# Rank phase: query projection issued earlier and split into two column parts, per-block follow-up work moved to earlier units, per-step semaphores trimmed

A Trainium2 kernel in raw Bass, reviewed for correctness before it was run.

## The reference

~~~python
import numpy as np
import jax
import jax.numpy as jnp
def _softmax(x, axis=-1):
    return jax.nn.softmax(x, axis=axis)
def _gelu(x):
    return jax.nn.gelu(x, approximate=True)
def _silu(x):
    return jax.nn.silu(x)
def _sigmoid(x):
    return jax.nn.sigmoid(x)
def _layernorm(x, axis=-1, eps=1e-05):
    m = jnp.mean(x, axis=axis, keepdims=True)
    v = jnp.var(x, axis=axis, keepdims=True)
    return (x - m) / jnp.sqrt(v + eps)
def _scatter_add(tgt, idx, src, axis=0):
    return tgt.at[idx].add(src)
def _segment_sum(src, seg, n):
    return jax.ops.segment_sum(src, seg, n)
kernel_name = 'mk_adj_resnorm_d1_adj_r2_8183cb'
def setup_inputs(seed: int=0):
    np.random.seed(seed)
    _w = jnp.asarray
    def _rec_inputs():
        import jax
        import jax.numpy as jnp
        _gk = jax.random.key(seed)
        x = -0.0005207 + 1.001 * jax.random.normal(jax.random.fold_in(_gk, 1), (4096, 128), jnp.float32)
        _w = (1.0 + jnp.arange(4096, dtype=jnp.float32)) ** (-0.5)
        _w = _w / _w.mean()
        _pij = jnp.clip(0.000976562 * _w[:, None] * _w[None, :], 0.0, 1.0)
        _a = jax.random.uniform(jax.random.fold_in(_gk, 2), (4096, 4096)) < _pij
        _a = jnp.logical_or(_a, jnp.eye(4096, dtype=bool))
        _af = _a.astype(jnp.float32)
        _af = _af * jax.random.uniform(jax.random.fold_in(_gk, 3), (4096, 4096), jnp.float32, 0.05, 1)
        adj = _af
        return (x, adj)
    x, adj = _rec_inputs()
    def _L0_gnn_setup():
        import jax, jax.numpy as jnp
        import numpy as np
        D_IN = 128
        D_ATTN = 64
        STEPS = 2
        TOP_P = 0.9
        TAU = 1.0
        LN_EPS = 1e-05
        N_NODES = 4096
        def _top_p_attention(X, W1, W2, W3):
            q = X @ W1.T @ W2.T
            k = X @ W3.T
            logits = q @ k.T / TAU
            probs = jax.nn.softmax(logits, axis=-1)
            idx = jnp.argsort(-probs, axis=-1)
            sp = jnp.take_along_axis(probs, idx, axis=-1)
            cs = jnp.cumsum(sp, axis=-1)
            keep_sorted = cs - sp < TOP_P
            rows = jnp.arange(probs.shape[0])[:, None]
            mask = jnp.zeros(probs.shape, dtype=bool).at[rows, idx].set(keep_sorted)
            A = probs * mask
            return A / jnp.maximum(A.sum(-1, keepdims=True), 1e-12)
        key = jax.random.key(seed)
        ks = jax.random.split(key, 8)
        N, d, da, steps = (N_NODES, D_IN, D_ATTN, STEPS)
        X = jax.random.normal(ks[0], (N, d), dtype=jnp.float32)
        S = jax.random.uniform(ks[1], (N, N), dtype=jnp.float32)
        W1 = jax.random.normal(ks[2], (da, d), dtype=jnp.float32) / np.sqrt(d)
        W2 = jax.random.normal(ks[3], (da, da), dtype=jnp.float32) / np.sqrt(da)
        W3 = jax.random.normal(ks[4], (da, d), dtype=jnp.float32) / np.sqrt(d)
        U1 = jax.random.normal(ks[5], (steps, d, d), dtype=jnp.float32) / np.sqrt(d)
        U2 = jax.random.normal(ks[6], (steps, d, d), dtype=jnp.float32) / np.sqrt(d)
        ln_g = jnp.ones((d,), dtype=jnp.float32)
        ln_b = jnp.zeros((d,), dtype=jnp.float32)
        return {'X': X, 'S': S, 'W1': W1, 'W2': W2, 'W3': W3, 'U1': U1, 'U2': U2, 'ln_g': ln_g, 'ln_b': ln_b}
    _L0_gnn_all = _L0_gnn_setup()
    _L0_gnn_in = {k: v for k, v in _L0_gnn_all.items() if k in ('W1', 'W2', 'W3', 'U1', 'U2', 'ln_g', 'ln_b')}
    del _L0_gnn_all
    return {'x': x, 'adj': adj, 'L0_gnn_W1': _L0_gnn_in['W1'], 'L0_gnn_W2': _L0_gnn_in['W2'], 'L0_gnn_W3': _L0_gnn_in['W3'], 'L0_gnn_U1': _L0_gnn_in['U1'], 'L0_gnn_U2': _L0_gnn_in['U2'], 'L0_gnn_ln_g': _L0_gnn_in['ln_g'], 'L0_gnn_ln_b': _L0_gnn_in['ln_b']}
def reference(x, adj, L0_gnn_W1, L0_gnn_W2, L0_gnn_W3, L0_gnn_U1, L0_gnn_U2, L0_gnn_ln_g, L0_gnn_ln_b):
    import jax
    import jax.numpy as jnp
    def _L0_gnn_ref(X, S, W1, W2, W3, U1, U2, ln_g, ln_b):
        import jax, jax.numpy as jnp
        import numpy as np
        D_IN = 128
        D_ATTN = 64
        STEPS = 2
        TOP_P = 0.9
        TAU = 1.0
        LN_EPS = 1e-05
        N_NODES = 4096
        def _top_p_attention(X, W1, W2, W3):
            q = X @ W1.T @ W2.T
            k = X @ W3.T
            logits = q @ k.T / TAU
            probs = jax.nn.softmax(logits, axis=-1)
            idx = jnp.argsort(-probs, axis=-1)
            sp = jnp.take_along_axis(probs, idx, axis=-1)
            cs = jnp.cumsum(sp, axis=-1)
            keep_sorted = cs - sp < TOP_P
            rows = jnp.arange(probs.shape[0])[:, None]
            mask = jnp.zeros(probs.shape, dtype=bool).at[rows, idx].set(keep_sorted)
            A = probs * mask
            return A / jnp.maximum(A.sum(-1, keepdims=True), 1e-12)
        N = X.shape[0]
        R = S + jnp.eye(N, dtype=X.dtype)
        R = R / R.sum(-1, keepdims=True)
        Z = jnp.zeros_like(X)
        Xf = X
        Xa = X
        for n in range(STEPS):
            A = _top_p_attention(Xa, W1, W2, W3)
            Xf = R @ Xf
            Xa = A @ Xa
            Z = Z + Xf @ U1[n].T + Xa @ U2[n].T
        h = X + Z
        mu = h.mean(-1, keepdims=True)
        var = jnp.mean((h - mu) ** 2, axis=-1, keepdims=True)
        return (h - mu) / jnp.sqrt(var + LN_EPS) * ln_g + ln_b
    x = _layernorm(x + _L0_gnn_ref(x, adj, L0_gnn_W1, L0_gnn_W2, L0_gnn_W3, L0_gnn_U1, L0_gnn_U2, L0_gnn_ln_g, L0_gnn_ln_b), axis=-1)
    return x
_drawn_inputs = setup_inputs
def setup_inputs(seed=0):
    import zlib
    import numpy as np
    out = dict(_drawn_inputs(seed))
    spreads = {'L0_gnn_ln_g': (1.0, 0.2), 'L0_gnn_ln_b': (0.0, 0.1)}
    factors = {}
    for name, (base, spread) in spreads.items():
        noise = np.random.default_rng([zlib.crc32(name.encode()), seed]).standard_normal(out[name].shape)
        drawn = base * np.exp(spread * noise) if base else spread * noise
        out[name] = jnp.asarray(drawn.astype(out[name].dtype))
    for name, factor in factors.items():
        out[name] = (out[name] * factor).astype(out[name].dtype)
    return out
~~~

## The kernel before

This version passed the check below.

Parts that the change does not touch are left out, as marked.

~~~python
import math
from contextlib import ExitStack
import concourse.bass as bass
from concourse import mybir
FP32 = mybir.dt.float32
FP32R = mybir.dt.float32r
BF16 = mybir.dt.bfloat16
INT32 = mybir.dt.int32
ALU = mybir.AluOpType
ACT = mybir.ActivationFunctionType
AX = mybir.AxisListType
def gnn_kernel(
    nc: bass.Bass,
    x: bass.AP,
    xT: bass.AP,
    adj: bass.AP,
    adjT: bass.AP,
    w1: bass.AP,
    w2T: bass.AP,
    w3T: bass.AP,
    u1T: bass.AP,
    u2T: bass.AP,
# ... lines 23 to 25 left out
):
    N, D = x.shape
    DA = w1.shape[0]
    STEPS = u1T.shape[1]
    P = 128
    T = N // P
    BI = adjT.shape[3]
    NB = N // BI
    TB = BI // P
    JT = N // P
    UNIT = 1024
    NU = N // UNIT
    UB = TB * NU
    MU = JT // 2
    CHUNK = 256
    CU = UNIT // CHUNK
    NC8 = NU * CU * 8
    TOP = 64
    ROUNDS = TOP // 8
    SORTS = 2 * ROUNDS
    NS = SORTS // (NU * CU)
    JQ = JT // 4
    assert JT == 2 * UB
    TOP_P = 0.9
    LN_EPS = 1e-5
    SPAN = 10.75
    assert (1 - TOP_P) / N > 2.0 ** -15.5
    FIRST = 10
    FINE = 23
    FLOOR = -20.0
    NONE = 1 << 20
    LOWEST = -1e30
    ctx = ExitStack()
    with ctx:
        def sb(name, shape, dt=FP32):
            return ctx.enter_context(nc.sbuf_tensor(name, shape, dt))
        def pb(name, shape, dt=FP32):
            return ctx.enter_context(nc.psum_tensor(name, shape, dt))
        def sem(name):
            return ctx.enter_context(nc.semaphore(name))
        xa_dram = nc.dram_tensor("xa_dram", [N, D], FP32, kind="Internal").ap()
        list_dram = [nc.dram_tensor(f"list_dram{s}", [N + P, 2], INT32, kind="Internal").ap() for s in range(STEPS)]
        cut_dram = [nc.dram_tensor(f"cut_dram{s}", [N, 1], FP32, kind="Internal").ap() for s in range(STEPS)]
        norm_dram = [nc.dram_tensor(f"norm_dram{s}", [P * T, 1], FP32, kind="Internal").ap() for s in range(STEPS)]
# ... lines 70 to 160 left out
        power = sb("power", [P, TB])
        rowexp = adj_in[:].rearrange("p h a b -> p h (a b)")
        rest = ebuf[:, 0:N // UNIT, :].rearrange("p a b -> p (a b)")
        psL = [pb(f"psL{b}", [P, UNIT]) for b in range(3)]
        psO = pb("psO", [P, BI])
        psT = pb("psT", [P, TB, D])
        psQ = psT[:].rearrange("p t d -> p (t d)")
        psS = psQ
        loaded = sem("loaded")
        ready = sem("ready")
        pool_c = sem("pool_c")
        met = sem("met")
        w_ps, w_sb, z_sb = sem("w_ps"), sem("w_sb"), sem("z_sb")
        chain_v = sem("chain_v")
        sorted_v = sem("sorted_v")
        chain_a = sem("chain_a")
        wiped = sem("wiped")
        stored = sem("stored")
        def step_sems(s):
            names = ["k_ps", "k_act", "k_dve"]
            for phase in ("r", "m"):
                names += [f"{phase}_{name}" for name in (
                    "q_ps", "q_hi", "q_lo",
                    "l_ps", "exp_done",
                    "o_sb", "n_ps", "y_sb",
                    "yt_ps", "yt_sb", "z_ps", "z_add")]
            names += ["umax", "adj_used", "nat_used"]
            names += ["st_rel", "st_prob", "st_half", "st_ehalf", "st_hard", "st_before", "st_place"]
            names += ["listed", "cut_out", "counted"]
            names += ["h_gid", "h_x", "h_ref", "h_xt", "h_xts", "h_q", "h_qhi", "h_qlo", "h_l", "h_exp",
                      "h_flag", "h_flags", "h_mid", "h_log", "h_cut", "h_norm", "h_out", "h_done"]
            names += ["norm_in", "cut_in", "cut_used", "masked", "mixed", "xa_out", "var_sb", "rstd_sb", "res_sb"]
            signals = {name: sem(f"{name}{s}") for name in names}
            for name in ("adj_in", "nat_in"):
                signals[name] = [sem(f"{name}{s}_{k}") for k in range(2)]
            return signals
        S = [step_sems(s) for s in range(STEPS)]
        block = ctx.enter_context(nc.Block())
        LOADS = 10
        def cols(i, w=BI):
            return bass.ds(i * w, w)
        def buffer(k, units):
            return 1 if k == units - 1 and units % 3 == 1 else k % 3
        def user_before(k, units):
            before = [b for b in range(-units, k) if buffer(b % units, units) == buffer(k, units)]
            return before[-1]
        def slot(k, units):
            return k * units // 16
        def features(s):
            return xn if s == 0 else xa
        def flows(s):
            return xn if s == 0 else xf
        @block.sync
        def _(sp):
            for dst, src in ((xn[:], x.rearrange("(t p) d -> p t d", p=P)), (xaT[:], xT), (w1_sb[:], w1),
                             (w2T_sb[:], w2T), (wk[:, 0:DA], w3T), (wk[:, DA:P], w3T), (u_sb[:, 0], u1T),
                             (u_sb[:, 1], u2T), (gain[:], ln_g), (shift[:], ln_b)):
                sp.dma_start(dst, src).then_inc(loaded, 16)
# ... lines 219 to 221 left out
            for s in range(STEPS):
                g = S[s]
                def rank_loads(i, first):
                    for r in range(4):
                        if not (first and r < 2):
                            sp.wait_ge(g["adj_used"], i * 4 + r - 1)
                        sp.dma_start(adj_in[:, r % 2], adjT[i, :, r * JQ:(r + 1) * JQ, :]).then_inc(g["adj_in"][r % 2], 16)
                rank_loads(0, True)
                with sp.Fori(1, NB) as i:
                    rank_loads(i, False)
                sp.wait_ge(g["h_done"], 1)
                sp.dma_start(norm[:], norm_dram[s].rearrange("(p t) o -> p (t o)", p=P)).then_inc(g["norm_in"], 16)
                def mix_loads(i, first):
                    if not first:
                        sp.wait_ge(g["cut_used"], i)
                    rows = cut_dram[s].rearrange("n o -> o n")[:, bass.ds(i * BI, BI)]
                    sp.dma_start(cutA[DA:DA + 1, :], rows).then_inc(g["cut_in"], 16)
                    sp.dma_start(cutA[DA + 1:DA + 2, :], rows).then_inc(g["cut_in"], 16)
                    sp.dma_start(cutB[DA + 1:DA + 2, :], rows).then_inc(g["cut_in"], 16)
                def mix_store(i):
                    if s < STEPS - 1:
                        sp.wait_ge(g["m_y_sb"], i + 1)
                        sp.dma_start(xa_dram[bass.ds(i * BI, BI), :].rearrange("(t p) d -> p t d", p=P),
                                     xa[:, bass.ds(i * TB, TB), :]).then_inc(g["xa_out"], 16)
                    else:
                        sp.wait_ge(g["res_sb"], i + 1)
                        sp.dma_start(out[bass.ds(i * BI, BI), :].rearrange("(t p) d -> p t d", p=P),
                                     t1[:]).then_inc(stored, 16)
# ... lines 250 to 258 left out
        def _(pool):
# ... lines 260 to 281 left out
            for s in range(STEPS):
                g = S[s]
                source = x if s == 0 else xa_dram
                if s == 0:
                    pool.wait_ge(wiped, 16 * STEPS)
                for i in range(NB):
                    pool.wait_ge(g["st_place"], i + 1)
                    rows = slice(i * TB, (i + 1) * TB)
                    with nc.allow_non_contiguous_dma(reason="cuts go out in row order"):
# ... lines 291 to 300 left out
                if s > 0:
                    pool.wait_ge(S[s - 1]["xa_out"], 16 * NB)
                pool.wait_ge(g["cut_out"], 32 * NB)
                pool.wait_ge(g["counted"], 1)
# ... lines 305 to 336 left out
                if s == STEPS - 1:
                    with pool.Fori(0, NB) as i:
                        for ln in range(2):
                            pool.wait_ge(g["var_sb"], i * 2 + ln + 1)
                            nc.gpsimd.tensor_tensor(rstd[:], var[:], power[:], ALU.pow).then_inc(g["rstd_sb"], 1)
        @block.tensor
        def _(pe):
            pe.wait_ge(loaded, 16 * LOADS)
            nc.tensor.matmul(psQ[:, 0:DA], w1_sb[:], w2T_sb[:], start=True, stop=True).then_inc(w_ps, 1)
            pe.wait_ge(w_sb, 1)
            pe.wait_ge(ready, 2)
            for s in range(STEPS):
                g = S[s]
                xs, fs = features(s), flows(s)
                if s > 0:
                    pe.wait_ge(S[s - 1]["m_z_add"], NB)
                nc.tensor.matmul(psQ, wk[:], xaT[:, 0:BI], start=True, stop=True).then_inc(g["k_ps"], 1)
                with pe.Fori(1, NB) as i:
                    pe.wait_ge(g["k_dve"], i)
                    nc.tensor.matmul(psQ, wk[:], xaT[:, cols(i)], start=True, stop=True).then_inc(g["k_ps"], 1)
                pe.wait_ge(g["k_dve"], NB)
                def finish_transpose(ph, i):
                    pe.wait_ge(g[f"{ph}_o_sb"], i + 1)
                    for t in range(TB):
                        last = nc.tensor.transpose(psT[:, t, :], oT[:, t * P:(t + 1) * P], ident[:])
                    last.then_inc(g[f"{ph}_n_ps"], 1)
                def finish_back(ph, i):
                    pe.wait_ge(g[f"{ph}_y_sb"], i + 1)
                    for t in range(TB):
                        last = nc.tensor.transpose(psT[:, t, :], yn[:, t, :], ident[:])
                    last.then_inc(g[f"{ph}_yt_ps"], 1)
                def finish_u(ph, i):
                    pe.wait_ge(g[f"{ph}_yt_sb"], i + 1)
                    for t in range(TB):
                        last = nc.tensor.matmul(psT[:, t, :], yT[:, t * P:(t + 1) * P],
                                                u_sb[:, 0 if ph == "r" else 1, s, :], start=True, stop=True)
                    last.then_inc(g[f"{ph}_z_ps"], 1)
                def rank_q(i):
                    nc.tensor.matmul(psQ, wq[:], xaT[:, cols(i)], start=True, stop=True).then_inc(g["r_q_ps"], 1)
                def rank_block(i, prev, more):
                    def adj_part(j):
                        r = j // JQ
                        if j % JQ == 0:
                            pe.wait_ge(g["adj_in"][r % 2], (i * 2 + r // 2) * 16 + 16)
                        last = nc.tensor.matmul(psO[:], fs[:, j, :], adj_in[:, r % 2, j % JQ, :],
                                                start=(j == 0), stop=(j == JT - 1))
                        if j % JQ == JQ - 1:
                            last.then_inc(g["adj_used"], 1)
                    pe.wait_ge(g["r_q_lo"], i + 1)
                    for t in range(TB):
                        for u in range(NU):
                            k = t * NU + u
                            if not (prev is None and user_before(k, UB) < 0):
                                pe.wait_ge(g["r_exp_done"], i * UB + user_before(k, UB) + 1)
                            for hb in range(2):
                                c = (u * 2 + hb) * BI
                                o = psL[buffer(k, UB)][:, hb * BI:(hb + 1) * BI]
                                nc.tensor.matmul(o, qA[:, t * P:(t + 1) * P], kA[:, c:c + BI], start=True, stop=False)
                                last = nc.tensor.matmul(o, qB[0:DA, t * P:(t + 1) * P], kB[0:DA, c:c + BI],
                                                        start=False, stop=True)
                            last.then_inc(g["r_l_ps"], 1)
                            if k == 1:
                                if prev is not None:
                                    pe.wait_ge(g["r_o_sb"], i)
                                adj_part(0)
                                adj_part(1)
                            if k > 0:
                                adj_part(2 * k)
                                adj_part(2 * k + 1)
                            if k == UB - 1 and more:
                                if prev is not None:
                                    pe.wait_ge(g["st_place"], prev + 1)
                                rank_q(i + 1)
                            if prev is not None:
                                if k == slot(2, UB):
                                    finish_transpose("r", prev)
                                if k == slot(7, UB):
                                    finish_back("r", prev)
                                if k == slot(10, UB):
                                    finish_u("r", prev)
                                if k == slot(14, UB):
                                    pe.wait_ge(g["r_z_add"], prev + 1)
                                    ranks(prev)
                def ranks(i):
                    pe.wait_ge(g["st_hard"], i + 1)
                    nc.tensor.matmul(psS[:, 0:TB], before[:], hard[:], start=True, stop=True)
                    nc.tensor.matmul(psS[:, TB:2 * TB], ones[:], hard[:], start=True, stop=True).then_inc(g["st_before"], 1)
                rank_q(0)
                rank_block(0, None, True)
                with pe.Fori(1, NB - 1) as i:
                    rank_block(i, i - 1, True)
                rank_block(NB - 1, NB - 2, False)
                pe.wait_ge(g["st_place"], NB - 1)
                finish_transpose("r", NB - 1)
                finish_back("r", NB - 1)
                finish_u("r", NB - 1)
# ... lines 433 to 436 left out
                def prepare(n):
                    pe.wait_ge(g["h_x"], n * 32 + 32)
                    nc.tensor.transpose(psT[:, 0, :], xg[:], ident[:]).then_inc(g["h_xt"], 1)
                    pe.wait_ge(g["h_xts"], n + 1)
                    nc.tensor.matmul(psQ[:, 0:P], wq[:], oT[:, 0:P], start=True, stop=True).then_inc(g["h_q"], 1)
                    pe.wait_ge(g["h_qlo"], n + 1)
                    for u in range(NU):
                        if u >= 3:
                            pe.wait_ge(g["h_exp"], n * NU + u - 2)
                        for hb in range(2):
# ... lines 447 to 449 left out
                            last = nc.tensor.matmul(o, qB[0:DA, 0:P], kB[0:DA, cc:cc + BI], start=False, stop=True)
                        last.then_inc(g["h_l"], 1)
                    pe.wait_ge(g["h_exp"], n * NU + NU)
                prepare(0)
# ... lines 454 to 458 left out
                def mix_q(i):
                    nc.tensor.matmul(psQ, wq[:], xaT[:, cols(i)], start=True, stop=True).then_inc(g["m_q_ps"], 1)
                def mix_block(i, prev, more):
                    def logits(u):
                        if not (prev is None and u < 2):
                            pe.wait_ge(g["m_exp_done"], i * MU + u - 1)
                        for hb in range(2):
# ... lines 466 to 468 left out
                            last = nc.tensor.matmul(o, kB[:, j * P:(j + 1) * P], qB[:], start=False, stop=True)
                        last.then_inc(g["m_l_ps"], 1)
                    def weigh(u):
                        pe.wait_ge(g["masked"], i * MU + u + 1)
                        if u == 0 and prev is not None:
                            pe.wait_ge(g["m_o_sb"], i)
                        for hb in range(2):
                            j = 2 * u + hb
                            last = nc.tensor.matmul(psO[:], xs[:, j, :], ekept[:, u % 2, hb * BI:(hb + 1) * BI],
                                                    start=(j == 0), stop=(j == JT - 1))
                        last.then_inc(g["mixed"], 1)
                    pe.wait_ge(g["m_q_lo"], i + 1)
                    LAG = 2
                    for u in range(MU):
# ... lines 483 to 485 left out
                        if prev is not None:
# ... lines 487 to 490 left out
                            if u == slot(9, MU):
                                finish_u("m", prev)
                            if u == slot(14, MU):
                                pe.wait_ge(g["m_z_add"], prev + 1)
                    if more:
                        mix_q(i + 1)
                    for u in range(MU - LAG, MU):
# ... lines 498 to 502 left out
                mix_block(NB - 1, NB - 2, False)
                finish_transpose("m", NB - 1)
                finish_back("m", NB - 1)
                finish_u("m", NB - 1)
        @block.scalar
        def _(act):
            act.wait_ge(w_ps, 1)
            nc.scalar.copy(wq[:, 0:DA], psQ[:, 0:DA])
            nc.scalar.copy(wq[:, DA:P], psQ[:, 0:DA]).then_inc(w_sb, 1)
            for s in range(STEPS):
                g = S[s]
                with act.Fori(0, NB) as i:
                    act.wait_ge(g["k_ps"], i + 1)
                    nc.scalar.copy(kA[:, cols(i)], psQ)
                    nc.scalar.copy(kB[0:DA, cols(i)], psQ[0:DA, :]).then_inc(g["k_act"], 1)
                def q_hi(ps, sb_, i):
                    act.wait_ge(ps, i + 1)
                    nc.scalar.copy(qA[:], psQ).then_inc(sb_, 1)
                def o_copy(ph, i):
                    if ph == "r":
                        act.wait_ge(g["adj_used"], i * 4 + 4)
                    else:
                        act.wait_ge(g["mixed"], i * MU + MU)
                    nc.scalar.copy(oT[:], psO[:]).then_inc(g[f"{ph}_o_sb"], 1)
                def y_copy(ph, i):
                    act.wait_ge(g[f"{ph}_yt_ps"], i + 1)
                    src = psT[:, :, :].rearrange("p t d -> p (t d)")
                    if ph == "m" and s < STEPS - 1:
                        nc.scalar.copy(xaT[:, cols(i)], src)
                    nc.scalar.copy(yT[:], src).then_inc(g[f"{ph}_yt_sb"], 1)
                def stats_prob(i):
                    act.wait_ge(g["st_rel"], i + 1)
                    nc.scalar.activation(ue[:], ud[:], ACT.Exp)
                    nc.scalar.activation(prob[:], rel[:], ACT.Exp).then_inc(g["st_prob"], 1)
                def stats_half(i):
                    act.wait_ge(g["st_half"], i + 1)
                    nc.scalar.activation(ehalf[:], half[:], ACT.Exp).then_inc(g["st_ehalf"], 1)
                def nat_load(i, k):
                    rows = adj[bass.ds(i * BI + (k // NU) * P, P), (k % NU) * UNIT:(k % NU + 1) * UNIT]
                    act.dma_start(nat_in[:, k % 2], rows).then_inc(g["nat_in"][k % 2], 16)
                def rank_block(i, prev, more):
                    for t in range(TB):
                        for u in range(NU):
                            k = t * NU + u
                            act.wait_ge(g["umax"], i * UB + k + 1)
                            ps = psL[buffer(k, UB)]
                            nc.scalar.activation(ps[:], ps[:], ACT.Exp, bias=umax[:, bass.ds(i * UB + k, 1)],
                                                 scale=1.0, accum_out=usum[:, bass.ds(i * UB + k, 1)]).then_inc(g["r_exp_done"], 1)
                            if s == 0:
                                act.wait_ge(g["nat_in"][k % 2], (i * (UB // 2) + k // 2) * 16 + 16)
                                nc.scalar.activation(nat_in[:, k % 2, :], nat_in[:, k % 2, :], ACT.Copy,
                                                     accum_out=rsum[:, bass.ds(i * UB + k, 1)]).then_inc(g["nat_used"], 1)
                                if k < UB - 2 or more:
                                    act.wait_ge(g["nat_used"], i * UB + k + 1)
                                    nat_load(i + (k + 2) // UB, (k + 2) % UB)
                            if k == UB - 3 and more:
                                q_hi(g["r_q_ps"], g["r_q_hi"], i + 1)
                            if k == UB - 2:
                                o_copy("r", i)
                            if prev is not None:
                                if k == slot(4, UB):
                                    stats_prob(prev)
                                if k == slot(8, UB):
                                    y_copy("r", prev)
                                if k == slot(12, UB):
                                    stats_half(prev)
                if s == 0:
                    nat_load(0, 0)
                    nat_load(0, 1)
                q_hi(g["r_q_ps"], g["r_q_hi"], 0)
                rank_block(0, None, True)
                with act.Fori(1, NB - 1) as i:
                    rank_block(i, i - 1, True)
                rank_block(NB - 1, NB - 2, False)
                stats_prob(NB - 1)
                y_copy("r", NB - 1)
                stats_half(NB - 1)
                act.wait_ge(g["counted"], 1)
                tiles = act.value_load(count[0:1, 0:1], min_val=1, max_val=T)
                def prepare(n):
                    act.wait_ge(g["h_xt"], n + 1)
                    nc.scalar.copy(oT[:, 0:P], psT[:, 0, :]).then_inc(g["h_xts"], 1)
                    act.wait_ge(g["h_q"], n + 1)
                    nc.scalar.copy(qA[:, 0:P], psQ[:, 0:P]).then_inc(g["h_qhi"], 1)
                    act.wait_ge(g["h_x"], n * 32 + 32)
                    turn = n % 2
                    for u in range(NU):
                        act.wait_ge(g["h_l"], n * NU + u + 1)
                        nc.scalar.activation(rowexp[:, bass.ds(turn, 1), u * UNIT:(u + 1) * UNIT].rearrange("p o a -> p (o a)"),
                                             psL[u % 3][:], ACT.Exp, bias=href[:], scale=1.0,
                                             accum_out=hsum[:, bass.ds(turn, 1), u]).then_inc(g["h_exp"], 1)
                prepare(0)
                with act.Fori(0, tiles) as c:
                    prepare(c + 1)
                    act.wait_ge(g["h_mid"], c + 1)
                    act.wait_ge(g["h_ref"], c + 1)
                    nc.scalar.activation(hlog[:], hmid[:], ACT.Ln).then_inc(g["h_log"], 1)
                    act.wait_ge(g["h_log"], c + 1)
                    nc.scalar.activation(hcut[:], hlog[:], ACT.Identity, bias=href_out[:], scale=-1.0).then_inc(g["h_cut"], 1)
                def mix_block(i, prev, more):
                    for u in range(MU):
                        act.wait_ge(g["m_l_ps"], i * MU + u + 1)
                        if not (prev is None and u < 2):
                            act.wait_ge(g["masked"], i * MU + u - 1)
                        nc.scalar.activation(eraw[:, u % 2, :], psL[u % 2][:], ACT.Exp).then_inc(g["m_exp_done"], 1)
                        if prev is not None and u == slot(7, MU):
# ... lines 609 to 619 left out
        def _(dve):
# ... lines 621 to 637 left out
            v.tensor_copy(z[:], xn[:])
            v.memset(cutB[DA:DA + 1, :], 0.0)
            v.memset(oT[:, 0:1], 1.0)
            v.memset(restart[:], 1.0)
            v.memset(t1[:], 1.0)
            link(v.memset(base[:], 0.0))
            v.memset(restart[:, :, 0:1], 0.0)
            link(v.tensor_copy(kB[DA:DA + 2, :].rearrange("p (b c) -> p b c", c=BI),
                               t1[DA:DA + 2, :, :].rearrange("p t d -> p (t d)").unsqueeze(1).to_broadcast([2, NB, BI])))
            for s in range(STEPS):
                g = S[s]
                with dve.Fori(0, NB) as i:
                    dve.wait_ge(g["k_act"], i + 1)
                    v.tensor_tensor(kA[DA:P, cols(i)], psQ[DA:P, :], kA[DA:P, cols(i)].bitcast(FP32),
                                    ALU.subtract).then_inc(g["k_dve"], 1)
                def bc(ap, n):
                    return ap.unsqueeze(2).to_broadcast([P, TB, n])
                def q_lo(hi, lo, i):
                    dve.wait_ge(hi, i + 1)
                    v.tensor_tensor(qB[0:DA, :], psQ[0:DA, :], qA[0:DA, :].bitcast(FP32), ALU.subtract).then_inc(lo, 1)
                def z_add(ph, i):
                    dve.wait_ge(g[f"{ph}_z_ps"], i + 1)
                    zb = z[:, bass.ds(i * TB, TB), :]
                    v.tensor_tensor(zb, psT[:], zb, ALU.add).then_inc(g[f"{ph}_z_add"], 1)
                def flow_y(i):
                    rb = rinv[:, bass.ds(i * TB, TB)]
                    if s == 0:
                        dve.wait_ge(g["nat_used"], (i + 1) * UB)
                    dve.wait_ge(g["r_n_ps"], i + 1)
                    link(v.tensor_tensor(t2[:], psT[:], flows(s)[:, bass.ds(i * TB, TB), :], ALU.add))
                    if s == 0:
                        link(v.tensor_reduce(s4[:], rsum[:, bass.ds(i * TB * NU, TB * NU)].rearrange("p (t u) -> p t u", u=NU),
                                             AX.X, ALU.add))
                        link(v.tensor_scalar(s4[:], s4[:], 1.0, None, ALU.add))
                        link(v.reciprocal(rb, s4[:]))
                    link(v.tensor_tensor(yn[:], t2[:], bc(rb, D), ALU.mult))
                    if s < STEPS - 1:
                        link(v.tensor_copy(xf[:, bass.ds(i * TB, TB), :], yn[:]))
                    dve.sem_inc(g["r_y_sb"], 1)
                def stats_rel(i):
                    link(v.tensor_copy(mx[:], top[:, :, 0]))
                    v.tensor_tensor(rel[:], top[:], bc(mx[:], TOP), ALU.subtract)
                    v.scalar_tensor_tensor(out=ud[:].rearrange("p (t u) -> p t u", u=NU),
                                           in0=umax[:, bass.ds(i * UB, UB)].rearrange("p (t u) -> p t u", u=NU),
                                           scalar=-1.0, in1=bc(mx[:], NU), op0=ALU.mult, op1=ALU.subtract)
                    link(v.tensor_tensor(c8r[:], c8[:], mx[:], ALU.subtract))
                    dve.sem_inc(g["st_rel"], 1)
                def stats_cut(i):
                    dve.wait_ge(g["st_prob"], i + 1)
                    link(v.scalar_tensor_tensor(out=ue[:], in0=usum[:, bass.ds(i * UB, UB)], scalar=TOP_P, in1=ue[:],
# ... lines 688 to 692 left out
                    link(v.tensor_tensor(keep[:], cum[:], bc(target[:], TOP), ALU.is_lt))
                def stats_bounds(i):
                    v.tensor_copy(hard[:], keep[:, :, TOP - 1])
                    link(v.tensor_tensor(cum[:], rel[:], keep[:], ALU.mult))
# ... lines 697 to 699 left out
                    link(v.tensor_scalar(under[:], under[:], FLOOR, None, ALU.max))
                def stats_kept(i):
                    link(v.tensor_tensor(keep[:], rel[:], bc(low[:], TOP), ALU.is_ge))
                    v.tensor_tensor(s4[:], c8r[:], low[:], ALU.is_ge)
# ... lines 704 to 739 left out
                def rank_block(i, prev, more):
# ... lines 741 to 743 left out
                    for t in range(TB):
                        for u in range(NU):
                            k = t * NU + u
                            arrived(g["r_l_ps"], i * UB + k + 1)
                            for c in range(CU):
                                at = (u * CU + c) * 8
                                last = v.max(cand[:, t % 2, at:at + 8], psL[buffer(k, UB)][:, c * CHUNK:(c + 1) * CHUNK])
                                if c == CU - 1:
                                    linked[0] += 1
                                    last.then_inc(chain_v, 1)
                                if prev is not None or t > 0:
                                    for n in range(NS):
                                        sort_step((t - 1) % TB, (u * CU + c) * NS + n)
                            dve.wait_ge(chain_v, linked[0])
                            at = u * CU * 8
                            v.tensor_reduce(umax[:, bass.ds(i * UB + k, 1)],
                                            cand[:, t % 2, at:at + CU * 8].rearrange("p (c e) -> p c e", e=8)[:, :, 0],
                                            AX.X, ALU.max, negate=True).then_inc(g["umax"], 1)
                            if u == NU - 1:
                                sort_over()
                            if prev is not None:
                                if k == NU - 1:
                                    stats_rel(prev)
                                if k == slot(5, UB):
                                    flow_y(prev)
                                if k == slot(8, UB):
                                    stats_cut(prev)
                                if k == slot(9, UB):
                                    stats_bounds(prev)
                                if k == slot(10, UB):
                                    stats_kept(prev)
                                if k == slot(12, UB):
                                    z_add("r", prev)
                                if k == slot(13, UB):
                                    stats_place(prev)
                            if k == UB - 2 and more:
                                q_lo(g["r_q_hi"], g["r_q_lo"], i + 1)
                q_lo(g["r_q_hi"], g["r_q_lo"], 0)
                rank_block(0, None, True)
                with dve.Fori(1, NB - 1) as i:
                    rank_block(i, i - 1, True)
                rank_block(NB - 1, NB - 2, False)
                for n in range(SORTS):
                    sort_step(TB - 1, n)
                sort_over()
                stats_rel(NB - 1)
                flow_y(NB - 1)
                stats_cut(NB - 1)
                stats_bounds(NB - 1)
                stats_kept(NB - 1)
                z_add("r", NB - 1)
                stats_place(NB - 1)
                link(v.tensor_scalar(s4[:, 0:1], base[:], 0.5 * P - 0.5, 1.0 / P, ALU.add, ALU.mult))
# ... lines 797 to 800 left out
                def prepare(n):
                    dve.wait_ge(g["h_qhi"], n + 1)
                    v.tensor_tensor(qB[0:DA, 0:P], psQ[0:DA, 0:P], qA[0:DA, 0:P].bitcast(FP32), ALU.subtract).then_inc(g["h_qlo"], 1)
                few = top[:].rearrange("p t k -> p (t k)")[:, 0:NC8]
                factor = [math.exp(SPAN / 2 ** k) for k in range(FINE + 1)]
# ... lines 806 to 808 left out
                def below(weights, out):
                    link(v.scalar_tensor_tensor(out=out, in0=weights, scalar=htry[:], in1=weights,
                                                op0=ALU.is_lt, op1=ALU.mult, accum_out=hrest[:]))
                def bisect(weights, out, target, k, last):
                    above(weights, out)
                    up = factor[k] if last else factor[k + 1]
# ... lines 815 to 873 left out
                def cut_rows(i):
                    dve.wait_ge(g["cut_in"], i * 48 + 48)
                    link(v.tensor_copy(cuth[DA:DA + 2, :], cutA[DA:DA + 2, :]))
                    link(v.scalar_tensor_tensor(out=qB[DA:DA + 2, :], in0=cuth[DA:DA + 2, :].bitcast(FP32), scalar=sign[DA:DA + 2, :],
# ... lines 878 to 890 left out
                def layer_norm(i, ln, src, dst):
# ... lines 892 to 897 left out
                    dve.sem_inc(g["var_sb"], 1)
                    dve.wait_ge(g["rstd_sb"], i * 2 + ln + 1)
                    link(v.tensor_tensor(dst, dst, bc(rstd[:], D), ALU.mult))
                def result(i):
# ... lines 902 to 907 left out
                    dve.sem_inc(g["res_sb"], 1)
                def mix_block(i, prev, more):
                    fresh_chain()
                    for u in range(MU):
                        dve.wait_ge(g["m_exp_done"], i * MU + u + 1)
                        if not (prev is None and u < 2):
                            dve.wait_ge(g["mixed"], i * MU + u - 1)
                        v.scalar_tensor_tensor(out=ekept[:, u % 2, :], in0=eraw[:, u % 2, :], scalar=1.0, in1=eraw[:, u % 2, :],
                                               op0=ALU.is_ge, op1=ALU.mult).then_inc(g["masked"], 1)
                        if prev is not None:
                            if u == slot(4, MU):
# ... lines 919 to 925 left out
                    if more:
                        mix_q_lo(i + 1)
                dve.wait_ge(g["norm_in"], 16)
                mix_q_lo(0)
                mix_block(0, None, True)
# ... lines 931 to 937 left out
BI = 512
def kernel(x, adj, L0_gnn_W1, L0_gnn_W2, L0_gnn_W3, L0_gnn_U1, L0_gnn_U2, L0_gnn_ln_g, L0_gnn_ln_b):
# ... lines 940 to 958 left out
    for name, a in arrays.items():
        a = np.ascontiguousarray(a)
        sent[f"in_{name}"] = a
        args.append(nc.dram_tensor(f"in_{name}", a.shape, mybir.dt.from_np(a.dtype), kind="ExternalInput").ap())
    result = nc.dram_tensor("out", (n, d), FP32, kind="ExternalOutput").ap()
# ... lines 964 to 967 left out
~~~

## The change

The rank phase waited at every block boundary because the next block's query projection was issued only after the last logits unit. The change issues `rank_q(i + 1)` before unit 13. Its first three 128-column tiles are copied and split into high and low parts while the current block still uses the fourth tile, and the fourth tile follows after unit 15 under `r_q_hi2` and `r_q_lo2`. To free the shared PSUM bank in time, the previous block's weight and statistics steps move to earlier units. Semaphores that a step never uses are no longer allocated, which pays for the new ones.

~~~diff
--- before.py
+++ after.py
@@ -183,16 +183,18 @@
                     "q_ps", "q_hi", "q_lo",
                     "l_ps", "exp_done",
                     "o_sb", "n_ps", "y_sb",
                     "yt_ps", "yt_sb", "z_ps", "z_add")]
-            names += ["umax", "adj_used", "nat_used"]
+            names += ["r_q_hi2", "r_q_lo2", "umax", "adj_used"]
             names += ["st_rel", "st_prob", "st_half", "st_ehalf", "st_hard", "st_before", "st_place"]
             names += ["listed", "cut_out", "counted"]
             names += ["h_gid", "h_x", "h_ref", "h_xt", "h_xts", "h_q", "h_qhi", "h_qlo", "h_l", "h_exp",
                       "h_flag", "h_flags", "h_mid", "h_log", "h_cut", "h_norm", "h_out", "h_done"]
-            names += ["norm_in", "cut_in", "cut_used", "masked", "mixed", "xa_out", "var_sb", "rstd_sb", "res_sb"]
+            names += ["norm_in", "cut_in", "cut_used", "masked", "mixed"]
+            names += ["xa_out"] if s < STEPS - 1 else ["var_sb", "rstd_sb", "res_sb"]
+            names += ["nat_used"] if s == 0 else []
             signals = {name: sem(f"{name}{s}") for name in names}
-            for name in ("adj_in", "nat_in"):
+            for name in ("adj_in", "nat_in")[:1 if s > 0 else 2]:
                 signals[name] = [sem(f"{name}{s}_{k}") for k in range(2)]
             return signals
         S = [step_sems(s) for s in range(STEPS)]
         block = ctx.enter_context(nc.Block())
@@ -383,10 +385,16 @@
                         if j % JQ == JQ - 1:
                             last.then_inc(g["adj_used"], 1)
                     pe.wait_ge(g["r_q_lo"], i + 1)
                     for t in range(TB):
+                        if t == TB - 1:
+                            pe.wait_ge(g["r_q_lo2"], i + 1)
                         for u in range(NU):
                             k = t * NU + u
+                            if k == UB - 3 and more:
+                                if prev is not None:
+                                    pe.wait_ge(g["st_place"], prev + 1)
+                                rank_q(i + 1)
                             if not (prev is None and user_before(k, UB) < 0):
                                 pe.wait_ge(g["r_exp_done"], i * UB + user_before(k, UB) + 1)
                             for hb in range(2):
                                 c = (u * 2 + hb) * BI
@@ -402,20 +410,17 @@
                                 adj_part(1)
                             if k > 0:
                                 adj_part(2 * k)
                                 adj_part(2 * k + 1)
-                            if k == UB - 1 and more:
-                                if prev is not None:
-                                    pe.wait_ge(g["st_place"], prev + 1)
-                                rank_q(i + 1)
                             if prev is not None:
                                 if k == slot(2, UB):
+                                    pe.wait_ge(g["r_q_lo2"], i + 1)
                                     finish_transpose("r", prev)
                                 if k == slot(7, UB):
                                     finish_back("r", prev)
-                                if k == slot(10, UB):
+                                if k == slot(9, UB):
                                     finish_u("r", prev)
-                                if k == slot(14, UB):
+                                if k == slot(12, UB):
                                     pe.wait_ge(g["r_z_add"], prev + 1)
                                     ranks(prev)
                 def ranks(i):
                     pe.wait_ge(g["st_hard"], i + 1)
@@ -514,11 +519,11 @@
                 with act.Fori(0, NB) as i:
                     act.wait_ge(g["k_ps"], i + 1)
                     nc.scalar.copy(kA[:, cols(i)], psQ)
                     nc.scalar.copy(kB[0:DA, cols(i)], psQ[0:DA, :]).then_inc(g["k_act"], 1)
-                def q_hi(ps, sb_, i):
+                def q_hi(ps, sb_, i, first=0, last=TB):
                     act.wait_ge(ps, i + 1)
-                    nc.scalar.copy(qA[:], psQ).then_inc(sb_, 1)
+                    nc.scalar.copy(qA[:, first * P:last * P], psQ[:, first * P:last * P]).then_inc(sb_, 1)
                 def o_copy(ph, i):
                     if ph == "r":
                         act.wait_ge(g["adj_used"], i * 4 + 4)
                     else:
@@ -554,23 +559,27 @@
                                                      accum_out=rsum[:, bass.ds(i * UB + k, 1)]).then_inc(g["nat_used"], 1)
                                 if k < UB - 2 or more:
                                     act.wait_ge(g["nat_used"], i * UB + k + 1)
                                     nat_load(i + (k + 2) // UB, (k + 2) % UB)
-                            if k == UB - 3 and more:
-                                q_hi(g["r_q_ps"], g["r_q_hi"], i + 1)
+                            if k == UB - 4 and more:
+                                q_hi(g["r_q_ps"], g["r_q_hi"], i + 1, 0, TB - 1)
                             if k == UB - 2:
                                 o_copy("r", i)
+                            if k == UB - 1 and more:
+                                q_hi(g["r_q_ps"], g["r_q_hi2"], i + 1, TB - 1, TB)
                             if prev is not None:
                                 if k == slot(4, UB):
                                     stats_prob(prev)
-                                if k == slot(8, UB):
+                                if k == slot(6, UB):
                                     y_copy("r", prev)
-                                if k == slot(12, UB):
+                                if k == slot(9, UB):
                                     stats_half(prev)
                 if s == 0:
                     nat_load(0, 0)
                     nat_load(0, 1)
-                q_hi(g["r_q_ps"], g["r_q_hi"], 0)
+                q_hi(g["r_q_ps"], g["r_q_hi"], 0, 0, TB - 1)
+                act.wait_ge(g["r_q_lo"], 1)
+                q_hi(g["r_q_ps"], g["r_q_hi2"], 0, TB - 1, TB)
                 rank_block(0, None, True)
                 with act.Fori(1, NB - 1) as i:
                     rank_block(i, i - 1, True)
                 rank_block(NB - 1, NB - 2, False)
@@ -651,11 +660,12 @@
                     v.tensor_tensor(kA[DA:P, cols(i)], psQ[DA:P, :], kA[DA:P, cols(i)].bitcast(FP32),
                                     ALU.subtract).then_inc(g["k_dve"], 1)
                 def bc(ap, n):
                     return ap.unsqueeze(2).to_broadcast([P, TB, n])
-                def q_lo(hi, lo, i):
+                def q_lo(hi, lo, i, first, last):
                     dve.wait_ge(hi, i + 1)
-                    v.tensor_tensor(qB[0:DA, :], psQ[0:DA, :], qA[0:DA, :].bitcast(FP32), ALU.subtract).then_inc(lo, 1)
+                    c = slice(first * P, last * P)
+                    v.tensor_tensor(qB[0:DA, c], psQ[0:DA, c], qA[0:DA, c].bitcast(FP32), ALU.subtract).then_inc(lo, 1)
                 def z_add(ph, i):
                     dve.wait_ge(g[f"{ph}_z_ps"], i + 1)
                     zb = z[:, bass.ds(i * TB, TB), :]
                     v.tensor_tensor(zb, psT[:], zb, ALU.add).then_inc(g[f"{ph}_z_add"], 1)
@@ -763,23 +773,26 @@
                                 sort_over()
                             if prev is not None:
                                 if k == NU - 1:
                                     stats_rel(prev)
-                                if k == slot(5, UB):
+                                if k == slot(4, UB):
                                     flow_y(prev)
+                                if k == slot(6, UB):
+                                    stats_cut(prev)
+                                if k == slot(7, UB):
+                                    stats_bounds(prev)
                                 if k == slot(8, UB):
-                                    stats_cut(prev)
+                                    stats_kept(prev)
                                 if k == slot(9, UB):
-                                    stats_bounds(prev)
-                                if k == slot(10, UB):
-                                    stats_kept(prev)
-                                if k == slot(12, UB):
                                     z_add("r", prev)
-                                if k == slot(13, UB):
+                                if k == slot(11, UB):
                                     stats_place(prev)
-                            if k == UB - 2 and more:
-                                q_lo(g["r_q_hi"], g["r_q_lo"], i + 1)
-                q_lo(g["r_q_hi"], g["r_q_lo"], 0)
+                            if k == UB - 3 and more:
+                                q_lo(g["r_q_hi"], g["r_q_lo"], i + 1, 0, TB - 1)
+                            if k == 0 and prev is not None:
+                                q_lo(g["r_q_hi2"], g["r_q_lo2"], i, TB - 1, TB)
+                q_lo(g["r_q_hi"], g["r_q_lo"], 0, 0, TB - 1)
+                q_lo(g["r_q_hi2"], g["r_q_lo2"], 0, TB - 1, TB)
                 rank_block(0, None, True)
                 with dve.Fori(1, NB - 1) as i:
                     rank_block(i, i - 1, True)
                 rank_block(NB - 1, NB - 2, False)
~~~

## The check

The check is the build for the chip, then a run in the instruction-level simulator with its race detector on. The run must end, and the outputs must be finite and agree with the reference within bounds. The ways it can end:

A. it passes
B. a data race: two accesses to the same memory (SBUF, PSUM or DRAM) that nothing orders, a PSUM bank conflict among them
C. a semaphore race: a wait that different increments can meet, or an increment or clear that is not ordered with a wait and can change what the wait sees
D. deadlock or hang: instructions wait on each other for ever, whether the build finds the cycle, the simulator stops, or the run times out
E. NaN or inf turns up in an output or on the way
F. wrong values: finite, but they differ from the reference by more than the check allows
G. a read of memory that was never written or still holds another tile's data, or an access out of bounds
H. the build refuses the kernel: no space, an operand or instruction that the hardware rules do not allow, or a check of the builder such as low-precision accumulation
I. the chip stops the program with an error

## The review, before the run

Numbers: NB = 8, TB = 4, NU = 4, UB = 16, so `slot(k, UB)` is k. Units 0–11 use query tiles 0–2, and units 12–15 use tile 3.

**The shared bank (`psT` = `psQ` = `psS`), highest risk.** The PSUM page says two engines touching one bank and quadrant collide, even read against read. The order in a middle block is:
- `rank_q(i)` is issued in the previous block. ACT copies columns 0:384 at its unit 12, and DVE `q_lo` reads them at its unit 13 after `r_q_hi`.
- ACT's second copy, at unit 15, follows `umax` of unit 15. DVE raises that after `q_lo` in program order, so the two reads cannot overlap.
- DVE reads columns 384:512 at unit 0 of the next block, after `r_q_hi2`.
- PE waits `r_q_lo2` before `finish_transpose` at unit 2.
- `flow_y` raises `r_y_sb` before `finish_back`. `y_copy` raises `r_yt_sb` before `finish_u`. `z_add` raises `r_z_add` before `ranks`. `st_place` precedes the next `rank_q`.

In the prologue no `umax` separates the two reads, and `act.wait_ge(g["r_q_lo"], 1)` does so instead. In block 0 `rank_q(1)` has no `st_place` wait, but PE has passed `r_q_lo2 >= 1` at t = 3.

**qA and qB.** The first copy overwrites columns 0:384 after `r_q_ps`, whose matmul follows unit 12's logits on PE. Their readers ended at unit 11. The second copy follows `umax` 15, hence `r_l_ps` 15, so tile 3 has no reader left. `q_lo` of tile 3 at DVE unit 0 also follows `r_l_ps` 15. PE reads tile 3 only after `r_q_lo2`.

**Counts.** `r_q_hi` and `r_q_lo` get one prologue increment plus blocks 0–6, making 8. `r_q_hi2` gets one plus blocks 0–6 at unit 15, making 8. `r_q_lo2` gets one plus blocks 1–7 at unit 0, making 8. The waits reach at most 8, and each semaphore has one incrementing engine.

**Deadlock.**
- ACT unit 6 `y_copy` waits for PE unit 7, which needs only exp 4 and `flow_y` at DVE unit 4.
- DVE unit 9 `z_add` waits for PE unit 9, which needs exp 6 and ACT's `y_copy`.
- DVE unit 11 `stats_place` waits for `ranks` at PE unit 12, which needs exp 9. ACT issues exp 9 before `stats_half`.
- PE unit 13 waits for `st_place`. ACT unit 12 waits for `rank_q`, and DVE unit 13 waits for ACT unit 12. Nothing points back.
- PE unit 2 waits for DVE unit 0, which needs ACT's unit 15 of the block before.

**Statistics scratch.** The order rel, flow, cut, bounds, kept, z_add, place is preserved. Everything after `stats_rel` already ran while `top` was being rewritten, so moving it earlier adds no hazard.

**Semaphores.** By count the total falls from 154 to 151. The slice `[:1 if s > 0 else 2]` drops only `nat_in` in step 1. Visible uses of `nat_used` and `nat_in` are under `s == 0`. `xa_out` is used for step 0 only. Pool's `var_sb` and `rstd_sb` and SP's `res_sb` are used only for the last step. `layer_norm` and `result` have unseen call sites.

**Operands and numerics.** The slices are contiguous and in bounds with unchanged dtypes. The per-element arithmetic is the same.

**Least trusted place.** `q_lo(hi, lo, i, first, last)` has no defaults, while `q_hi` received them for the mix phase. `mix_q_lo` is not shown and is unchanged. If it calls `q_lo` with three arguments, tracing stops with a missing-argument error. The deliberate defaults on `q_hi` alone suggest that `q_lo` has no other caller, and `prepare` writes its own subtraction out in full. This is the one suspicion that no visible line closes.

Chances: A 0.73, B 0.06, C 0.02, D 0.05, E 0.01, F 0.02, G 0.01, H 0.09, I 0.01.

Forecast: A.

## The result

The version passed the check.

## An earlier try

An earlier version of this change failed with a data race:

~~~text
PsumBankConflict: PSUM bank conflict (core 0): DVE READ(psT) and the earlier Activation READ(psT) both use PSUM bank 7, partitions 0-31, and nothing orders them: the earlier instruction is Activation instruction #22 and engine DVE is only synchronized with Activation instructions through #21. Two engines may not access one 2048-byte PSUM bank within the same 32-partition quadrant at the same time, reads included and whether or not their bytes overlap (here partitions 0-127 on Activation and 0-63 on DVE): the bank is one single-ported RAM per partition and the hardware does not arbitrate. On trn2 the NEFF runs to completion and NRT reports TRAINIUM_NC_ERROR_TYPE_PSUM_COLLISION (NRT_EXEC_COMPLETED_WITH_ERR, code 1004), a colliding read can return corrupted data and a colliding Activation or DVE write is mostly dropped; measured for every pairing of a PE write, an Activation read or write and a DVE read or write in one block, clean across quadrants and across banks. Order the two with a semaphore wait, or put them on different banks. (neuron-cc's scheduler fences such pairs, in a pass concourse does not run; Tile serializes the accesses to each PSUM bank.)
[cut]
~~~

From that version to this one:

~~~diff
--- before.py
+++ after.py
@@ -571,18 +571,19 @@
                                     stats_prob(prev)
                                 if k == slot(6, UB):
                                     y_copy("r", prev)
                                 if k == slot(9, UB):
                                     stats_half(prev)
                 if s == 0:
                     nat_load(0, 0)
                     nat_load(0, 1)
                 q_hi(g["r_q_ps"], g["r_q_hi"], 0, 0, TB - 1)
+                act.wait_ge(g["r_q_lo"], 1)
                 q_hi(g["r_q_ps"], g["r_q_hi2"], 0, TB - 1, TB)
                 rank_block(0, None, True)
                 with act.Fori(1, NB - 1) as i:
                     rank_block(i, i - 1, True)
                 rank_block(NB - 1, NB - 2, False)
                 stats_prob(NB - 1)
                 y_copy("r", NB - 1)
                 stats_half(NB - 1)
                 act.wait_ge(g["counted"], 1)
~~~

## Which parts matter

Each of these was run through the same check:

- the change without its part at lines 406 to 417 (from `if k == UB - 1 and more:`) of the kernel before: failed with a data race ("PsumBankConflict: PSUM bank conflict (core 0): PE WRITE(psT) and the earlier DVE READ(psT) both use PSUM bank 7, partitions 0-31, and nothing orders them: the earlier instruction is DVE instruction #129 and engine PE is only synchronized with DVE instructions through #128. Two engines may not access one 2048-byte PSUM bank within the same 32-partition quadrant at the same time, reads included and whether or not their bytes overlap (here partitions 0-63 on DVE and 0-127 on PE): the bank is one single-ported RAM per partition and the hardware does not arbi")

## Why

**Shape of the change.** NB is 8, TB and NU are 4, UB is 16, so `slot(k, UB)` equals k. `psT`, `psQ` and `psS` are one PSUM bank. The query projection, the transposes, the weight products and the rank sums all pass through it, so every pair of engines there needs an order, reads included.

**Prologue, decided by the earlier try.** ACT copies columns 0:384, then 384:512. DVE's first `q_lo` waits only for the first copy. Without a wait between the copies, ACT's second read and DVE's first read were free to overlap.

The tool reported "engine DVE is only synchronized with Activation instructions through #21" and blamed #22. Counting engine instructions and DMA starts but not waits, ACT issues two `wq` copies, 16 copies over the eight `kA`/`kB` trips and two `nat_load` starts. The two query copies are then #21 and #22. The partitions, 0-127 against 0-63, also fit `q_hi` and `psQ[0:DA, c]`.

The added line `act.wait_ge(g["r_q_lo"], 1)` places the second copy after DVE's read. Disjoint columns do not help, since the rule is per bank and quadrant.

**Block boundary, same pair.** Here no extra wait is needed. DVE does the first `q_lo` at unit 13 and raises `umax` of unit 15 later. ACT passes `act.wait_ge(g["umax"], i * UB + k + 1)` for unit 15 before its second copy. DVE's second `q_lo`, at unit 0 of the next block, waits for `r_q_hi2`.

**PE writes after those reads.** The part at lines 406 to 417 removes the old `rank_q(i + 1)`, adds the `r_q_lo2` wait before `finish_transpose`, and moves `finish_u` and `ranks`. Left out, the run failed with a PE write against a DVE read on partitions 0-63.

The likely pair is in block 0. With the part left out, `rank_q(1)` is issued before unit 13's logits and again after unit 15's. Unit 15 reuses the buffer of unit 13, so PE has waited for exp 13, hence for `umax` 13. DVE's very next instruction is the unit 13 `q_lo`, and nothing orders the second `rank_q` after it. That adjacency fits "DVE instruction #129" with PE synchronized "through #128"; the number 129 itself is not counted out here.

**The `r_q_lo2` wait.** By the code it is needed on its own (not run). Before unit 2's transposes, the latest ACT work that PE would otherwise have waited for is exp 15 of the previous block, with `o_copy` before it. Both come before the second copy on ACT and before DVE's unit 0 read.

**Slots.** In code order, PE's `st_place` wait now stands at the top of unit 13. `ranks` at the old unit 14 would come after that wait on the same engine. `stats_place` at DVE's old unit 13 would need unit 13's logits, which PE issues only after the wait. At PE unit 12 and DVE unit 11 both come before it. The old slots would close a cycle (not run as a deadlock, since the race comes first).

**Data and counts.** `rank_q(i + 1)` follows unit 12's logits, so columns 0:384 of `qA` and `qB` have no reader left. Tile 3 is overwritten only after `umax` 15. `r_q_hi`, `r_q_lo`, `r_q_hi2` and `r_q_lo2` each receive eight increments, and the waits reach at most eight.

**Not settled.** The left-out run combines several edits. It does not show separately that the `r_q_lo2` wait or each slot move is necessary. No run isolates the semaphore trimming. Nothing shows how much time the change saves.

## On a chip

The Trainium skill's page on PSUM says the chip neither arbitrates nor stalls on a bank collision: the run ends with status 1004 and colliding reads mostly return wrong data, so correctness on a chip rests on the semaphore orders above. No chip run is shown, and any gain in speed rests on nothing shown.

## The review in hindsight

The forecast was right. The deciding step was comparing the two sites of the split copy separately: "In the prologue no `umax` separates the two reads, and `act.wait_ge(g["r_q_lo"], 1)` does so instead." That is the line whose absence failed in the earlier try.

The review also listed the `r_q_lo2` wait before `finish_transpose`, and `st_place` before the next `rank_q`. Both belong to the chain of orders on that bank. The part that was left out holds the first of them, although that run's report fits the doubled `rank_q` better than a missing `r_q_lo2` wait.

The place it trusted least, a possible three-argument caller of `q_lo`, turned out harmless: the check passed, so the kernel built and ran. Marking it as open rather than counting it as closed was sound. The deadlock section states why the new slots are free of a cycle, but it does not say that the old slots 14 and 13 would have closed one, which is the reason the moves are tied to the earlier `rank_q`.

## What to carry to other kernels

When one PSUM read is split into parts with their own semaphores, check every part on one engine against every part on the other, by bank and quadrant and not by columns. Do it again in the prologue: an order that the steady loop gets from an unrelated semaphore may be missing there, as the earlier try showed. When a write to a shared bank is moved earlier, remove the old issue and recheck the engines' last reads; with that part left out, the run ended in a PE write against a DVE read.
